# A change to a kernel

A Trainium2 kernel in raw Bass. Each change is traced through the code before it is run; then its result is given, and at the end why.

## The inputs

The reference program's inputs, by name, type and shape:

~~~text
x: float32 [3125, 256]
src: int32 [50000]
dst: int32 [50000]
edge_attr_64: float32 [50000, 64]
edge_weight: float32 [50000]
L0_gnn_W: float32 [256, 256]
L0_gnn_att_src: float32 [8, 32]
L0_gnn_att_dst: float32 [8, 32]
L0_gnn_bias: float32 [256]
L0_gnn_ln_w: float32 [256]
L0_gnn_ln_b: float32 [256]
L0_ffn_router_w: float32 [8, 256]
L0_ffn_w1: float32 [8, 256, 256]
L0_ffn_b1: float32 [8, 256]
L0_ffn_w2: float32 [8, 256, 256]
L0_ffn_b2: float32 [8, 256]
L1_gnn_W1: float32 [256, 576]
L1_gnn_b1: float32 [256]
L1_gnn_W2: float32 [256, 256]
L1_gnn_b2: float32 [256]
L1_gnn_W_ih: float32 [768, 256]
L1_gnn_b_ih: float32 [768]
L1_gnn_W_hh: float32 [768, 256]
L1_gnn_b_hh: float32 [768]
L1_ffn_router_w: float32 [32, 256]
L1_ffn_router_b: float32 [32]
L1_ffn_W1: float32 [32, 256, 64]
L1_ffn_b1: float32 [32, 64]
L1_ffn_W2: float32 [32, 64, 256]
L1_ffn_b2: float32 [32, 256]
L2_gnn_weight: float32 [256, 256]
L2_gnn_bias: float32 [256]
L2_ffn_Wr: float32 [256, 8]
L2_ffn_br: float32 [8]
L2_ffn_W1: float32 [8, 256, 256]
L2_ffn_b1: float32 [8, 256]
L2_ffn_g1: float32 [8, 256]
L2_ffn_be1: float32 [8, 256]
L2_ffn_m1: float32 [8, 256]
L2_ffn_v1: float32 [8, 256]
L2_ffn_W2: float32 [8, 256, 256]
L2_ffn_b2: float32 [8, 256]
L2_ffn_g2: float32 [8, 256]
L2_ffn_be2: float32 [8, 256]
L2_ffn_m2: float32 [8, 256]
L2_ffn_v2: float32 [8, 256]
L2_ffn_Wo: float32 [8, 256, 256]
L2_ffn_bo: float32 [8, 256]
L3_gnn_c1_w1: float32 [256, 256]
L3_gnn_c1_b1: float32 [256]
L3_gnn_c1_w2: float32 [256, 256]
L3_gnn_c1_b2: float32 [256]
L3_gnn_c1_g: float32 [256]
L3_gnn_c1_b: float32 [256]
L3_gnn_bn1_g: float32 [256]
L3_gnn_bn1_b: float32 [256]
L3_gnn_c2_w1: float32 [256, 256]
L3_gnn_c2_b1: float32 [256]
L3_gnn_c2_w2: float32 [256, 256]
L3_gnn_c2_b2: float32 [256]
L3_gnn_c2_g: float32 [256]
L3_gnn_c2_b: float32 [256]
L3_gnn_bn2_g: float32 [256]
L3_gnn_bn2_b: float32 [256]
L3_ffn_gate_w: float32 [256, 16]
L3_ffn_gate_b: float32 [16]
L3_ffn_w1: float32 [16, 256, 512]
L3_ffn_b1: float32 [16, 512]
L3_ffn_w2: float32 [16, 512, 256]
L3_ffn_b2: float32 [16, 256]
L3_ffn_gamma: float32 [256]
L3_ffn_beta: float32 [256]
~~~

## The kernel

This version passes the check below. Parts that the changes do not touch are left out, as marked.

~~~python
# ... lines 1 to 3 stand in the diff
F32 = mybir.dt.float32
I32 = mybir.dt.int32
BF16 = mybir.dt.bfloat16
ALU = mybir.AluOpType
ACT = mybir.ActivationFunctionType
AX = mybir.AxisListType.X
N, D, E = 3125, 256, 50000
P = 125
NB = N // P
K = D // 128
EC = E // P
NT = (E + NB * 127) // 128 + 1
NT += -NT % 32
SLOTS = NT * 128
G = 8
GROUPS = NT // G
U = 4
HEADS, HC = 8, 32
ED = 64
CH = 4
# ... lines 24 to 27 left out
XG = D + 8
def chunk_blocks(c):
    return range(CH * c, min(CH * c + CH, NB))
class Chain:
    def __init__(self, eng, sem, base=0):
        self.eng, self.sem, self.base, self.n = eng, sem, base, 0
        self.meanwhile = None
    def step(self, ins):
        ins.then_inc(self.sem, 1)
        self.n += 1
    def sync(self):
        self.eng.wait_ge(self.sem, self.base + self.n)
    def link(self, ins):
        self.step(ins)
        if self.meanwhile:
            self.meanwhile()
        self.sync()
    def loop(self, i, per):
        body = Chain(self.eng, self.sem, self.base + self.n + i * per)
# ... lines 47 to 59 left out
def phase(nc, name):
    with nc.cleanup_on_exit(), ExitStack() as ctx:
        def sb(what, shape, dt=F32):
            return ctx.enter_context(nc.sbuf_tensor(f"{name}_{what}", shape, dt))
        def sem(what):
            return nc.alloc_semaphore(f"{name}_{what}")
        yield sb, sem
def bc(ap, n):
    return ap.unsqueeze(2).to_broadcast([ap.shape[0], ap.shape[1], n])
def bc_mid(ap, n):
    return ap.unsqueeze(1).to_broadcast([ap.shape[0], n, ap.shape[1]])
# ... lines 71 to 80 left out
def place_vectors():
    place, tile, at = {}, 0, 0
    for name, e, f in VECTORS:
        rows = e * f // 128
        if at + rows > 128:
            tile, at = tile + 1, 0
# ... lines 87 to 89 left out
TURNED = [("L1_gnn_W1", 256, 576), ("L0_ffn_router_w", 8, 256)]
# ... lines 91 to 100 left out
AG = 4
AR = 6
ER = 3
def turning(nc, S, A, sb, names):
    natural = {n: sb(n, [128, -(-r // 128), c]) for n, r, c in names}
    turned = {n: sb(n + "_t", [128, -(-c // 128), r]) for n, r, c in names}
    loads, jobs, stores = [], [], []
    for n, r, c in names:
# ... lines 109 to 112 left out
        for a in range(-(-r // 128)):
            for b in range(-(-c // 128)):
                rows, cols = min(128, r - a * 128), min(128, c - b * 128)
# ... lines 116 to 124 left out
class Ranking:
    def __init__(self, S, sb, sem, name, bank, addr, blk):
        self.name, self.bank, self.addr, self.blk = name, bank, addr, blk
        self.key = sb(f"{name}_key", [P, EC])
        self.counted, self.based, self.step = sem(f"{name}_counted"), sem(f"{name}_based"), sem(f"{name}_step")
        self.ge = S.acc[:].rearrange("p t c -> p (t c)").bitcast(BF16)[:, 0:(NB + 1) * EC]\
            .rearrange("p (b e) -> p b e", e=EC)
        self.onehot = S.xn[:].rearrange("p t c -> p (t c)").bitcast(BF16)[:, 0:NB * EC]\
# ... lines 133 to 142 left out
    def dve(self, dve, S, T, meanwhile=None):
        ch = Chain(dve, self.step)
        ge, onehot = self.ge, self.onehot
# ... lines 146 to 195 left out
        self.ch = ch
    def blocks(self, dve, S, T):
        ch = self.ch
# ... lines 199 to 204 left out
    RING = 3
    def __init__(self, S, A, sb, sem):
        self.S, self.A = S, A
        self.addr, self.blk = sb("edge_slot", [P, SC], I32), S.local["src"]
        self.stage, self.pad = sb("edge_stage", [P, self.RING, SG, EW]), sb("edge_pad", [P, EW])
        self.loaded = [sem(f"edge_rows_in{r}") for r in range(self.RING)]
        self.scattered = [sem(f"edge_rows_out{r}") for r in range(self.RING)]
        self.pads_out, self.go = sem("edge_pads_out"), sem("edge_go")
        self.groups, self.columns = 0, 0
# ... lines 214 to 249 left out
def front(nc, S, A, scatter, gat):
    place, ntiles = place_vectors()
    S.column = {name: tile * 128 + at for name, (tile, at, _) in place.items()}
    AGROUPS = EC // AG
    a_src, node, most = gat.a_src, gat.node, gat.most
    with phase(nc, "front") as (sb, sem):
        vec = sb("vec", [128, ntiles, 128])
        turned, loads, jobs, stores = turning(nc, S, A, sb, TURNED)
        vec_zero, consts, pads_set = sem("vec_zero"), sem("consts"), sem("pads_set")
        keys_in, loaded, blocks_turned, blocks_copied, stored = (
            sem(x) for x in ("keys_in", "loaded", "blocks_turned", "blocks_copied", "stored"))
# ... lines 261 to 267 left out
        T = Tables()
        T.one_t, T.ones_p, T.before = sb("one_t", [128, EC]), sb("ones_p", [P, 128]), sb("before", [P, P])
        T.iota_t, T.pad_no = sb("iota_t", [128, NT]), sb("pad_no", [P, PADC])
        T.count, T.total, T.free = sb("count", [P, NB]), sb("total", [128, NB]), sb("free", [128, NB])
        T.tiles_i, T.tiles = sb("tiles_i", [128, NB], I32), sb("tiles", [128, NB])
# ... lines 273 to 276 left out
        src = Ranking(S, sb, sem, "src", 6, scatter.addr, scatter.blk)
# ... lines 278 to 282 left out
        stage = back[0:P, 0:EC, :]
# ... lines 284 to 297 left out
        NW = 5
        work = sb("work", [P, NW, D])
# ... lines 300 to 511 left out
def layer_norm(nc, S, name, turn=True):
# ... lines 513 to 515 left out
        dve_step, var_ready, root_ready = sem("dve_step"), sem("var_ready"), sem("root_ready")
        normed, turned, emptied = sem("blocks_normed"), sem("blocks_turned"), sem("banks_emptied")
# ... lines 518 to 550 left out
def inverse_root(ch, dve, S, src, eps, var, root, inv, var_ready, root_ready, n=1):
# ... lines 552 to 559 left out
class Group:
    def __init__(self, n, slot, turn, least):
        self.n, self.slot, self.turn, self.least = n, slot, turn, least
    def tiles(self):
        return bass.ds(self.n * G, G)
    def next(self):
        return Group(self.n + 1, (self.slot + 1) % U, self.turn + (self.slot + 1) // U, self.least + 1)
    def previous(self):
        return Group(self.n - 1, (self.slot - 1) % U, self.turn + (self.slot - 1) // U, self.least - 1)
    def since(self, back):
        assert isinstance(self.n, int) or self.least >= back
        return self.least >= back
    def tile_since(self, t, back):
        assert isinstance(self.n, int) or self.least * G + t >= back
        return self.least * G + t >= back
def pipeline(eng, *stages, groups=GROUPS):
    def step(i, g):
        for lag, stage in stages:
            n = U * i + (g - lag)
            if not isinstance(i, int):
                stage(Group(n, (g - lag) % U, i + (g - lag) // U, 2 * U + g - lag))
            elif 0 <= n < groups:
                stage(Group(n, n % U, n // U, n))
# ... lines 583 to 590 left out
def gather_groups(pool, ends, table, rows, free, gathered, go, after=None):
# ... lines 592 to 602 left out
def rows_in(q):
    return (q.turn + 1) * 16 * G
def one_hots(dve, S, q, onehot, local, selected):
    dve.tensor_tensor(onehot[:, q.slot % onehot.shape[1]], bc_mid(S.iota[:, 0:P], G), bc(local[:, q.tiles()], P),
                      ALU.is_equal).then_inc(selected, 1)
def even_turn(q):
    return (q.n // 2 + 1) * 16 if isinstance(q.n, int) else (q.turn * (U // 2) + q.slot // 2 + 1) * 16
def accumulate(dve, S, q, ids, width, banks, summed, added, tiles=range(G)):
    for t in tiles:
        b = ids.of(q, t)
        dve.wait_ge(summed, q.n * G + t + 1)
        if q.tile_since(t, 1):
            dve.wait_ge(added, q.n * G + t)
        here = S.acc[:, bass.ds(b, 1), 0:width].rearrange("p a c -> p (a c)")
        dve.tensor_tensor(here, here, S.ps[0:P, t % banks, 0:width], ALU.add).then_inc(added, 1)
def turn(pe, S, q, bank, onehot_b, selected, turned, turned_out, banks=2):
    pe.wait_ge(selected, q.n + 1)
    if q.since(banks):
        pe.wait_ge(turned_out, 2 * (q.n - banks + 1))
    for t in range(G):
        ins = pe.transpose(S.ps[:, bank + q.slot % banks, :].bitcast(BF16)[0:P, t * 128:(t + 1) * 128],
                           onehot_b[:, q.slot % 2, t, :], S.ident_b[:])
    ins.then_inc(turned, 1)
def widen(act, S, q, bank, onehot_b, onehot, onehot_t, turned, turned_out, banks=2):
    act.wait_ge(turned, q.n + 1)
    act.copy(onehot_t[:, q.slot % 2],
             S.ps[:, bank + q.slot % banks, :].bitcast(BF16)[0:P, :].rearrange("p (t e) -> p t e", e=128))\
        .then_inc(turned_out, 1)
    act.copy(onehot[:, q.slot], onehot_b[:, q.slot % 2]).then_inc(turned_out, 1)
class BlockIds:
    def __init__(self, nc, eng, blk):
        self.nc, self.engine, self.blk = nc, eng.engine, blk
    def of(self, q, t):
        if t == 0:
            _, self.values = self.nc.values_load_multi_w_load_instructions(
                self.blk[0:1, q.tiles()], engines=[self.engine], min_val=0, max_val=NB - 1,
                skip_runtime_bounds_check_because="the sort counts the starts of blocks 1 to NB - 1 that lie at or "
                                                  "below the tile, so the id lies in 0 to NB - 1")
        return self.values[t]
# ... lines 642 to 651 left out
def gat(nc, S, A, tables, edges):
    ends, local, blk = S.end["dst"], S.local["dst"], S.blk["dst"]
# ... lines 654 to 656 left out
    with phase(nc, "gat") as (sb, sem):
        dve_step = sem("dve_step")
        ch = Chain(None, dve_step)
        gathered = [sem(f"max_gathered{u}") for u in range(U)]
        go, far_ready, masked, rounded, spread, reduced, merged = (
            sem(f"max_{x}") for x in ("go", "far_ready", "masked", "rounded", "spread", "reduced", "merged"))
        with nc.Block() as block, ExitStack() as ctx:
            def mb(what, shape, dt=F32):
                return ctx.enter_context(nc.sbuf_tensor(f"gat_{what}", shape, dt))
# ... lines 666 to 692 left out
                    def stage(q):
                        dve.wait_ge(spread, q.n * G + t + 1)
                        k = 2 * (t % 4)
                        dve.tensor_reduce(red[:, q.slot, t, :],
                                          S.ps[0:P, k:k + 2, :].rearrange("p k (h e) -> p (k h) e", e=128),
                                          AX, ALU.max).then_inc(reduced, 1)
                    return stage
                def merge(t):
                    def stage(q):
                        b = ids.of(q, t)
                        dve.wait_ge(reduced, q.n * G + t + 1)
                        if q.tile_since(t, 1):
                            dve.wait_ge(merged, q.n * G + t)
                        here = at_block(most, b)
                        dve.tensor_tensor(here, here, red[:, q.slot, t, :], ALU.max).then_inc(merged, 1)
# ... lines 708 to 729 left out
        gathered = [sem(f"gathered{u}") for u in range(U)]
        go, selected, turned, turned_out, looked_up, scoring = (
            sem(x) for x in ("go", "selected", "turned", "turned_out", "looked_up", "scoring"))
        shifted, weighted, scaled, summed, added, self_ready, self_exp, nodes_ready = (
            sem(x) for x in ("shifted", "weighted", "scaled", "summed", "added", "self_ready", "self_exp",
                             "nodes_ready"))
        with nc.Block() as block, ExitStack() as ctx:
            def mb(what, shape, dt=F32):
                return ctx.enter_context(nc.sbuf_tensor(f"gat_{what}2", shape, dt))
# ... lines 739 to 774 left out
                def scale(q):
                    dve.wait_ge(weighted, q.n + 1)
                    v = rows[:, q.slot, :, 0:D].rearrange("e t (h c) -> e t h c", h=HEADS)
                    wt = rows[:, q.slot, :, D:XG].unsqueeze(3).to_broadcast([128, G, HEADS, HC])
                    dve.tensor_tensor(v, v, wt, ALU.mult).then_inc(scaled, 1)
# ... lines 780 to 787 left out
                def weigh(q):
                    act.wait_ge(shifted, q.n + 1)
                    act.activation(rows[:, q.slot, :, D:XG], score[:, q.slot % 2], ACT.Exp).then_inc(weighted, 1)
# ... lines 791 to 796 left out
                def total(q):
                    pe.wait_ge(scaled, q.n + 1)
                    for t in range(G):
                        if q.tile_since(t, 4):
                            pe.wait_ge(added, q.n * G + t - 3)
                        pe.matmul(S.ps[0:P, t % 4, 0:XG], onehot[:, q.slot, t, :], rows[:, q.slot, t, :],
                                  start=True, stop=True).then_inc(summed, 1)
# ... lines 804 to 815 left out
        with nc.Block() as block, ExitStack() as ctx:
            stats = ctx.enter_context(nc.sbuf_tensor("gat_stats", [P, NB, 6], F32))
            mv = ctx.enter_context(nc.sbuf_tensor("gat_mv", [P, NB, 2], F32))
            var, root, inv = (ctx.enter_context(nc.sbuf_tensor(f"gat_{x}", [P, NB], F32)) for x in ("var", "root", "inv"))
# ... lines 820 to 856 left out
def expert_weights(nc, S, A, name, n, rule, weights, bias, comb, comb_t, b2=None, target=None, base=None,
                   picked=None, edges=None):
# ... lines 859 to 864 left out
        col, pair = sb("col", [P, NB]), sb("pair", [P, NB, 2])
        if picked:
            at_f, pair = picked
        dve_step, act_step = sem("dve_step"), sem("act_step")
        loaded, product, exp_ready, exp_done, combined, turned, emptied, biased, added = (
            sem(x) for x in ("loaded", "product", "exp_ready", "exp_done", "combined", "turned", "emptied",
                             "biased", "added"))
# ... lines 872 to 993 left out
        fetched, go, pe_go = sem("constants_fetched"), sem("go"), sem("pe_go")
        loaded = [sem(f"weights_loaded{h}") for h in range(2)]
        done = [sem(f"weights_used{h}") for h in range(2)]
        first, hidden, middle, hidden2, last, added, masks, masked_sem = (
            sem(x) for x in ("first", "hidden", "middle", "hidden2", "last", "added", "masks", "masked"))
# ... lines 999 to 1188 left out
    def __init__(self, function, bias, scale=None):
        self.function, self.tables = function, [bias] + ([scale] if scale else [])
    def apply(self, act, out, in_, mine):
        scale = {"scale": mine[1]} if len(mine) > 1 else {}
# ... lines 1193 to 1212 left out
def mpnn(nc, S, A):
    ends, local, blk = S.end["src"], S.local["src"], S.blk["src"]
    w1t = S.turned["L1_gnn_W1"]
    with phase(nc, "mpnn") as (sb, sem):
        own = sb("own", [P, NB, 3, D], BF16)
        loaded, product, split, out_own, out_other, stored, back_in, taken = (
            sem(x) for x in ("loaded", "product", "split", "out_own", "out_other", "stored", "back_in", "taken"))
        with nc.Block() as block, ExitStack() as ctx:
# ... lines 1221 to 1223 left out
            back = ctx.enter_context(nc.sbuf_tensor("mpnn_back", [128, NT, 2], F32))
# ... lines 1225 to 1273 left out
        gathered = [sem(f"gathered{u}") for u in range(U)]
        edges_in = [sem(f"edges_in{u}") for u in range(2)]
        (go, selected, turned, turned_out, widened, products, messages, joined, rectified, summed, added, ready) = (
            sem(x) for x in ("go", "selected", "turned", "turned_out", "widened", "products", "messages", "joined",
                             "rectified", "summed", "added", "ready"))
        with nc.Block() as block, ExitStack() as ctx:
            def mb(what, shape, dt=F32):
                return ctx.enter_context(nc.sbuf_tensor(f"mpnn_{what}", shape, dt))
# ... lines 1282 to 1305 left out
                def select(q):
                    if q.since(2):
                        dve.wait_ge(widened, q.n - 1)
                    one_hots(dve, S, q, onehot_b, local, selected)
                def message(t):
                    def stage(q):
                        half, m = t // (G // 2), t % (G // 2)
                        if m == 0:
                            dve.wait_ge(edges_in[half], 16 * (q.n + 1))
                        dve.wait_ge(products, q.n * G + t + 1)
                        v = edge[:, half, m, :]
                        dve.tensor_tensor(v, v, S.ps[:, 2 + t % PB, 0:D], ALU.add).then_inc(messages, 1)
                    return stage
                def join(half):
                    def stage(q):
                        if half == 0:
                            dve.wait_ge(gathered[q.slot], rows_in(q))
                        at = slice(half * (G // 2), (half + 1) * (G // 2))
                        dve.wait_ge(messages, q.n * G + at.stop)
                        v = rows[:, q.slot, at, 0:D]
                        dve.tensor_tensor(v, v, edge[:, half], ALU.add).then_inc(joined, 1)
# ... lines 1327 to 1389 left out
def gru(nc, S, A):
    with phase(nc, "gru") as (sb, sem):
# ... lines 1392 to 1397 left out
        (loaded, dve_step, turned, turned_out, aggregated, agg_out, gates, gates_out, sig, cand, tanh) = (
            sem(x) for x in ("loaded", "dve_step", "turned", "turned_out", "aggregated", "agg_out", "gates",
                             "gates_out", "sigmoids", "candidates", "tanhs"))
        with nc.Block() as block:
# ... lines 1402 to 1453 left out
            def _(act):
                for s in range(NB + 4):
                    if s < NB:
# ... lines 1457 to 1461 left out
                        act.copy(degree[:, s % 2, :], S.ps[0:1, s % 2, K * P:(K + 1) * P]).then_inc(turned_out, 1)
# ... lines 1463 to 1506 left out
def ffn1(nc, S, A):
    n = 32
    with phase(nc, "ffn1") as (sb, sem):
# ... lines 1510 to 1512 left out
        with phase(nc, "ffn1m") as (sb2, sem2):
            comb_b = sb2("comb_b", [n, N], BF16)
            sel = sb2("sel", [n, n // 2, 128], BF16)
            steps, zeroed, ready = sem2("steps"), sem2("zeroed"), sem2("ready")
            with nc.Block() as block:
# ... lines 1518 to 1526 left out
                def _(dve):
                    dve.tensor_copy(comb_b[:], comb_t[:]).then_inc(ready, 1)
                    dve.wait_ge(ready, 1)
# ... lines 1530 to 1532 left out
            def last(e):
                v = A["L1_ffn_W2"].rearrange("(q j) h d -> q (j h) d", j=2)
                pick = v[bass.ds(e, 1)] if not isinstance(e, int) else v[e:e + 1]
                return pick.rearrange("a p d -> p a d")
            experts(nc, S, "experts1", n // 2, first, None, last, 128,
                    Layer(ACT.Relu, (S.pcol, S.column["L1_ffn_b1"])), None, comb, S.acc, masked=(sel, comb_b))
            with nc.Block() as block:
                @block.vector
# ... lines 1541 to 1560 stand in the diff
    c.link(tt(s2, s2, rd, ALU.mult))
    c.link(ts(s, s2, 1e-18, None, ALU.max))
    def series():
        c.link(ts(s2m, s2, 0.05, None, ALU.min))
        c.link(ts(r1, s2m, 1.0 / 11, None, ALU.mult))
        c.link(stt(r1, r1, 1.0 / 9, s2m, ALU.add, ALU.mult))
# ... lines 1567 to 1581 left out
    c.link(ts(m, p, -1.0, 1.0, ALU.mult, ALU.add))
    c.link(dve.reciprocal(m, m))
    c.link(stt(p, p, 1.0, m, ALU.add, ALU.mult))
    ask(ACT.Ln, p, p, 1.0, last_of_series)
    c.link(stt(r2, p, 0.5, m, ALU.mult, ALU.mult))
    c.link(tt(r2, r2, r1, ALU.subtract))
# ... lines 1588 to 1596 stand in the diff
    c.link(ts(r1, s2m, 1.0 / 11, None, ALU.mult))
    for k in (9, 7, 5, 3):
        c.link(stt(r1, r1, 1.0 / k, s2m, ALU.add, ALU.mult))
    c.link(ts(r1, r1, 1.0, None, ALU.add))
    c.link(ts(p, s, 1.0 - 2.0 ** -23, None, ALU.min))
    c.link(ts(m, p, -1.0, 1.0, ALU.mult, ALU.add))
    c.link(dve.reciprocal(m, m))
    c.link(stt(p, p, 1.0, m, ALU.add, ALU.mult))
    ask(ACT.Ln, p, p, 1.0)
    c.link(dve.reciprocal(m, s))
    c.link(stt(r2, p, 0.5, m, ALU.mult, ALU.mult))
    c.link(tt(r2, r2, r1, ALU.subtract))
    c.link(ts(m, s2, 0.04, None, ALU.is_gt))
    c.link(tt(r2, r2, m, ALU.mult))
# ... lines 1611 to 1766 stand in the diff
        v, cols = sb("v", [P, NB, D]), sb("cols", [P, 18, NB])
        uT = sb("uT", [128, 2, K, P])
        junk = sb("junk", [P, D])
        tiny = sb("tiny", [P, 12])
        loaded, u_ready, turned, turned_out, product, emptied = (
            sem(x) for x in ("loaded", "u_ready", "turned", "turned_out", "product", "emptied"))
        jobs = []
        with nc.Block() as block:
# ... lines 1775 to 1780 left out
            def _(dve):
                ch = Chain(dve, dve_step)
                tt, ts, stt = dve.tensor_tensor, dve.tensor_scalar, dve.scalar_tensor_tensor
                acc = S.acc[:, :, 0:D]
                x2, V, Y, X, n2, n1, c1, c2, rd, p, m, un, pn, at, g, s2m, r1, r2 = (cols[:, k, :] for k in range(18))
                def ask(func, out, in_, scale):
                    jobs.append((func, out, in_, scale))
                    dve.sem_inc(act_ask, 1)
                    dve.wait_ge(act_done, len(jobs))
                def dots(out, a, b):
                    for t in range(NB):
                        ch.link(dve.tensor_tensor_reduce(junk[:], a[:, t, :], b[:, t, :], 1.0, 0.0, ALU.mult, ALU.add,
                                                         out[:, t:t + 1]))
# ... lines 1794 to 1809 left out
                def combine(out, a, b):
# ... lines 1811 to 1813 left out
                    for t in range(NB):
                        bt = b[:, t, :] if b is not bias else bias[:]
                        ch.step(stt(out[:, t, :], bt, c2[:, t:t + 1], out[:, t, :], ALU.mult, ALU.add))
                    ch.sync()
                def scale(y, by):
# ... lines 1819 to 1831 stand in the diff
                ch.link(tt(g, g, un, ALU.mult))
                ask(ACT.Tanh, g, g, 0.5)
                ch.link(dve.reciprocal(m, un))
                ch.link(tt(g, g, m, ALU.mult))
                scale(acc, g)
                dots(V, S.xn, acc)
# ... lines 1838 to 1886 left out
            def _(act):
                for n, (func, out, in_, scale) in enumerate(jobs[:4]):
                    act.wait_ge(act_ask, n + 1)
                    act.activation(out, in_, func, scale=scale).then_inc(act_done, 1)
# ... lines 1891 to 1896 left out
                for n, (func, out, in_, scale) in enumerate(jobs[4:]):
                    act.wait_ge(act_ask, 4 + n + 1)
                    act.activation(out, in_, func, scale=scale).then_inc(act_done, 1)
# ... lines 1900 to 1920 left out
def ffn2(nc, S, A):
    n = 8
    with phase(nc, "ffn2") as (sb, sem):
# ... lines 1924 to 1927 left out
        with phase(nc, "ffn2a") as (sb2, sem2):
            tmp = sb2("tmp", [128, 2, 3, 2 * n])
            dve_step, ask, done = sem2("dve_step"), sem2("ask"), sem2("done")
            with nc.Block() as block:
# ... lines 1932 to 1937 left out
                def _(dve):
                    ch = Chain(dve, dve_step)
                    for l in range(2):
                        b, g, be, m, var = (S.pcol[:, S.column[f"L2_ffn_{x}{l + 1}"]:S.column[f"L2_ffn_{x}{l + 1}"] + 2 * n]
                                            for x in ("b", "g", "be", "m", "v"))
                        bias, scale = aff[:, l, 0, :], aff[:, l, 1, :]
# ... lines 1944 to 1962 left out
def column_norm(ch, dve, src, stats, mv, sem_ask, sem_done, count, eps, gamma, beta, tmp, affine):
    for k in range(K):
        for c in range(NCHUNK):
            at = CH * c * P
# ... lines 1967 to 1981 left out
def hyperconv(nc, S, A, n, hT):
    ends, local, blk = S.end["dst"], S.local["dst"], S.blk["dst"]
# ... lines 1984 to 2022 left out
            def mb(what, shape, dt=F32):
                return ctx.enter_context(nc.sbuf_tensor(f"conv{n}_{what}", shape, dt))
# ... lines 2025 to 2033 left out
                def select(q):
                    if q.since(U):
                        dve.wait_ge(weighted, (q.n - U + 1) * G)
                    dve.tensor_copy(wts[:, q.slot], S.edge_w[:, q.tiles()]).then_inc(selected, 1)
                    dve.tensor_tensor(onehot_b[:, q.slot], bc_mid(S.iota[:, 0:P], G), bc(local[:, q.tiles()], P),
                                      ALU.is_equal).then_inc(selected, 1)
# ... lines 2040 to 2044 left out
                def weigh(q):
                    act.wait_ge(selected, 2 * q.n + 2)
                    if q.since(U):
                        act.wait_ge(summed, (q.n - U + 1) * G)
                    for t in range(G):
                        act.activation(weight_of[:, q.slot, t, :], onehot_b[:, q.slot, t, :], ACT.Copy,
                                       scale=wts[:, q.slot, t:t + 1]).then_inc(weighted, 1)
# ... lines 2052 to 2054 left out
                def total(q):
                    pe.wait_ge(gathered[q.slot], rows_in(q))
                    for t in range(G):
                        pe.wait_ge(weighted, q.n * G + t + 1)
                        if q.since(1):
                            pe.wait_ge(added, q.n * G + t - 7)
                        pe.matmul(S.ps[0:P, t, 0:D], weight_of[:, q.slot, t, :], rows[:, q.slot, t, :],
                                  start=True, stop=True).then_inc(summed, 1)
# ... lines 2063 to 2066 left out
            def mb(what, shape, dt=F32):
                return ctx.enter_context(nc.sbuf_tensor(f"conv{n}_{what}", shape, dt))
# ... lines 2069 to 2153 left out
def sort_picks(nc, S, A, key, expert_of, node_of, pick_of, w2, w2_in):
    PC, T = 2 * NB, PICK_TILES
    HALF = NE3 // 2
# ... lines 2157 to 2251 left out
def picked_experts(nc, S, A, expert_of, node_of, pick_of, w2, w2_in):
# ... lines 2253 to 2255 left out
    with phase(nc, "mlp") as (sb, sem):
# ... lines 2257 to 2275 left out
        with nc.Block() as block:
# ... lines 2277 to 2285 left out
            def _(pool):
                def gather(q):
# ... lines 2288 to 2292 left out
                    pool.indirect_dma_start(
                        out=rows[:, q.slot, :], out_offset=None, in_=S.rows_b,
                        in_offset=bass.IndirectOffsetOnAxis(ap=gi[:, q.slot, 0:1], axis=0)).then_inc(gathered[q.slot], 16)
# ... lines 2296 to 2355 left out
            def _(dve):
                def fetch(q):
# ... lines 2358 to 2360 left out
                    dve.tensor_copy(bias[:, q.slot, :],
                                    S.pcol[:, bass.ds(e * KF + first_bias, KF)]).then_inc(bias_in, 1)
                def evacuate(q):
                    dve.wait_ge(second, q.n + 1)
                    if q.since(U):
                        dve.wait_ge(stored[q.slot], q.turn * 16)
                    dve.tensor_copy(y[:, q.slot, :], S.ps[:, 4 + q.slot % 2, 0:D]).then_inc(evacuated, 1)
                run(dve, (0, fetch), (2, evacuate))
def ffn3(nc, S, A, out):
    n = NE3
    with phase(nc, "ffn3") as (sb, sem):
        at_f, pair = sb("experts_of", [P, NB, 2]), sb("weights_of", [P, NB, 2])
# ... lines 2373 to 2383 left out
        with phase(nc, "weigh") as (sb2, sem2):
            z = sb2("z", [P, NB, 2, D])
            loaded, weighed = sem2("loaded"), sem2("weighed")
            with nc.Block() as block:
# ... lines 2388 to 2393 left out
                def _(dve):
                    dve.wait_ge(loaded, 16)
                    for j in range(2):
                        if j:
                            dve.wait_ge(weighed, NB)
                        for t in range(NB):
                            dve.scalar_tensor_tensor(S.acc[:, t, 0:D], z[:, t, j, :], pair[:, t, j:j + 1],
                                                     S.acc[:, t, 0:D], ALU.mult, ALU.add).then_inc(weighed, 1)
                    dve.wait_ge(weighed, 2 * NB)
    with phase(nc, "final") as (sb, sem):
# ... lines 2404 to 2406 left out
        loaded, dve_step, var_ready, root_ready, finished, stored = (
            sem(x) for x in ("loaded", "dve_step", "var_ready", "root_ready", "finished", "stored"))
        with nc.Block() as block:
            @block.sync
            def _(sp):
# ... lines 2412 to 2414 left out
                sp.dma_start(out.rearrange("(t p) c -> p t c", p=P), S.x[:]).then_inc(stored, 16)
                sp.wait_ge(stored, 16)
# ... lines 2417 to 2429 left out
                ch.link(dve.tensor_tensor(S.x[:], S.x[:], y, ALU.add))
                dve.sem_inc(finished, 1)
def plan(nc, S, A, out):
    return [
        lambda: up_to_messages(nc, S, A),
        lambda: layer_norm(nc, S, "ln2"),
# ... lines 2436 to 2442 stand in the diff
        lambda: layer_norm(nc, S, "ln6"),
        lambda: hypergraph(nc, S, A),
        lambda: layer_norm(nc, S, "ln7"),
        lambda: ffn3(nc, S, A, out),
    ]
def build(nc, A, out):
    S = Shared()
    with ExitStack() as ctx:
        def sb(name, shape, dt=F32):
            return ctx.enter_context(nc.sbuf_tensor(name, shape, dt))
# ... lines 2453 to 2488 left out
~~~

## The check

Each version is built for the chip and then run in the instruction-level simulator with its race detector on. The run must end, and the outputs must be finite and agree with the reference within bounds. A version can fail by a data race, a semaphore race, a deadlock, NaN or inf, wrong values, a read of memory that it has not written, or a refusal by the build. The simulator fills memory that was never written with NaN and refuses most reads of bytes that still belong to an earlier tile.

## Change 1, to the kernel above

~~~diff
--- before.py
+++ after.py
@@ -1,3 +1,4 @@
+import itertools
 from contextlib import ExitStack, contextmanager
 import concourse.bass as bass
 from concourse import mybir
@@ -1541,20 +1542,20 @@
                 def _(dve):
                     ch = Chain(dve, steps)
                     ch.link(dve.scalar_tensor_tensor(S.x[:], S.acc[:, :, 0:D], 0.0, S.x[:], ALU.max, ALU.add))
-def coefficients(c, dve, b, X, Y, V, w, ask):
+def coefficients(c, dve, b, X, Y, V, w, own_share, ask):
     tt, ts, stt = dve.tensor_tensor, dve.tensor_scalar, dve.scalar_tensor_tensor
     den, rd, A, B, s2, s2m, r1, s, p, m, r2, cw, large = (b(k) for k in range(13))
-    c.step(stt(A, V, -2.0, Y, ALU.mult, ALU.add))
+    c.step(stt(A, V, 2.0, Y, ALU.mult, ALU.subtract))
     c.step(ts(B, X, -1.0, 1.0, ALU.mult, ALU.add))
     c.link(tt(den, X, Y, ALU.mult))
-    c.step(tt(s2, A, X, ALU.add))
+    c.step(tt(s2, X, A, ALU.subtract))
     c.link(stt(den, V, -2.0, den, ALU.mult, ALU.add))
     c.step(ts(rd, den, 1.0, MIN_NORM, ALU.add, ALU.max))
     c.step(ts(s2, s2, 0.0, None, ALU.max))
     c.link(ts(den, den, 1.0, 0.0, ALU.add, ALU.max))
     c.step(ts(cw, B, MIN_NORM, None, ALU.max))
     c.link(dve.reciprocal(rd, rd))
-    c.step(ts(A, A, 1.0, None, ALU.add))
+    c.step(ts(own_share, A, -1.0, None, ALU.add))
     c.link(tt(den, den, rd, ALU.mult))
     c.step(tt(cw, cw, w, ALU.mult))
     c.link(tt(s2, s2, den, ALU.mult))
@@ -1588,9 +1589,6 @@
     c.link(tt(r2, r2, large, ALU.mult))
     c.link(tt(r1, r1, r2, ALU.add))
     c.link(tt(cw, cw, r1, ALU.mult))
-    c.step(stt(A, A, -1.0, cw, ALU.mult, ALU.mult))
-    c.link(tt(B, B, cw, ALU.mult))
-    return A, B
 def artanh_ratio(c, dve, s2, s, s2m, r1, p, m, r2, ask):
     tt, ts, stt = dve.tensor_tensor, dve.tensor_scalar, dve.scalar_tensor_tensor
     c.link(ts(s2m, s2, 0.05, None, ALU.min))
@@ -1611,156 +1609,218 @@
     c.link(tt(r1, r1, r2, ALU.add))
 def hyperbolic(nc, S, A):
     ends, local, blk = S.end["dst"], S.local["dst"], S.blk["dst"]
-    FILL_EVERY = 2
-    COEF = 41
+    W = 2 * G
+    NS = NT // W
+    RING = 3
+    COEF = 38
     with phase(nc, "hyp") as (sb, sem):
-        dve_step, act_ask, act_done = sem("dve_step"), sem("act_ask"), sem("act_done")
+        dve_step = sem("dve_step")
         ch = Chain(None, dve_step)
         with ExitStack() as ctx:
-            nodes = ctx.enter_context(nc.sbuf_tensor("hyp_nodes", [P, NB, D + 8], F32))
+            nodes = ctx.enter_context(nc.sbuf_tensor("hyp_nodes", [P, NB, D + 1], F32))
             junk = ctx.enter_context(nc.sbuf_tensor("hyp_junk", [128, 2, D], F32))
             stored, filled = sem("stored"), sem("filled")
             with nc.Block() as block:
                 @block.sync
                 def _(sp):
                     sp.wait_ge(filled, 1)
-                    sp.dma_start(S.rows.rearrange("(t p) c -> p t c", p=P), nodes[:]).then_inc(stored, 16)
+                    sp.dma_start(S.rows_c.rearrange("(t p) c -> p t c", p=P), nodes[:]).then_inc(stored, 16)
                     sp.wait_ge(stored, 16)
                 @block.vector
                 def _(dve):
                     ch.eng = dve
                     ch.step(dve.memset(S.acc[:], 0.0))
-                    ch.step(dve.tensor_copy(nodes[:, :, 0:D], S.xn[:]))
-                    ch.link(dve.memset(nodes[:, :, D:], 0.0))
+                    ch.link(dve.tensor_copy(nodes[:, :, 0:D], S.xn[:]))
                     for t in range(NB):
                         ch.link(dve.tensor_tensor_reduce(junk[0:P, t % 2, :], S.xn[:, t, :], S.xn[:, t, :], 1.0, 0.0,
                                                          ALU.mult, ALU.add, nodes[:, t, D:D + 1]))
                     ch.sync()
                     dve.sem_inc(filled, 1)
-            gathered = [sem(f"gathered{u}") for u in range(U)]
-            (go, selected, turned, turned_out, looked_up, dotted, ready, scaled, summed, added,
-             coef_step) = (
-                sem(x) for x in ("go", "selected", "turned", "turned_out", "looked_up", "dotted",
-                                 "coefs_ready", "scaled", "summed", "added", "coef_step"))
+            gathered = [sem(f"gathered{u}") for u in range(2 * RING)]
+            (go, selected, turned, opened, looked_up, columns_in, dotted, own_in, act_ask, act_done, coef_step, ready,
+             weighed, summed, added) = (
+                sem(x) for x in ("go", "selected", "turned", "opened", "looked_up", "columns_in", "dotted", "own_in",
+                                 "act_ask", "act_done", "coef_step", "coefs_ready", "weighed", "summed", "added"))
             jobs = []
             with nc.Block() as block, ExitStack() as ctx2:
                 def mb(what, shape, dt=F32):
                     return ctx2.enter_context(nc.sbuf_tensor(f"hyp_{what}", shape, dt))
-                rows = mb("rows", [128, U, G, XG])
-                onehot_b, onehot = mb("onehot_b", [128, 2, G, P], BF16), mb("onehot", [128, U, G, P])
-                onehot_t = mb("onehot_t", [P, 2, G, 128])
-                X, V = mb("X", [128, 2, G]), mb("V", [128, 2, G])
-                Y, wts = mb("Y", [128, 2, G]), mb("wts", [128, 2, G])
-                cols = mb("cols", [128, 2, 13, G])
-                LB = 3
+                rows = mb("rows", [128, RING, W, D + 1])
+                onehot_b = mb("onehot_b", [128, RING, W, P], BF16)
+                room = S.xT[:].rearrange("p k n -> p (k n)")
+                weight_of = room[:, 0:W * P].rearrange("p (t e) -> p t e", e=P)
+                onehot_t = room[0:P, W * P:W * (P + 128)].rearrange("p (t e) -> p t e", e=128)
+                X, V = mb("X", [128, 2, W]), mb("V", [128, 2, W])
+                Y, wts = mb("Y", [128, 2, W]), mb("wts", [128, 2, W])
+                cols = mb("cols", [128, 2, 13, W])
+                LB = 4
+                def bank_of(t):
+                    return S.ps[:, 4 + t % LB, 0:D + 1]
+                def blocks_of(eng, k):
+                    _, values = nc.values_load_multi_w_load_instructions(
+                        blk[0:1, k * W:(k + 1) * W], engines=[eng.engine], min_val=0, max_val=NB - 1,
+                        skip_runtime_bounds_check_because="the sort counts the starts of blocks 1 to NB - 1 that lie at "
+                                                          "or below the tile, so the id lies in 0 to NB - 1")
+                    return values
                 @block.gpsimd
                 def _(pool):
-                    gather_groups(pool, ends, S.rows, rows, summed, gathered, go)
+                    for n in range(GROUPS):
+                        u, k = n % (2 * RING), n // 2
+                        if n >= 2 * RING:
+                            pool.wait_ge(summed, (n - 2 * RING + 1) * G)
+                        for t in range(G):
+                            pool.indirect_dma_start(
+                                out=rows[:, k % RING, (n % 2) * G + t, :], out_offset=None, in_=S.rows_c,
+                                in_offset=bass.IndirectOffsetOnAxis(ap=ends[:, n * G + t:n * G + t + 1], axis=0))\
+                                .then_inc(gathered[u], 16)
                 @block.vector
                 def _(dve):
-                    ids = BlockIds(nc, dve, blk)
-                    def columns(q):
-                        h = q.slot % 2
-                        dve.wait_ge(gathered[q.slot], rows_in(q))
-                        dve.tensor_copy(wts[:, h], S.edge_w[:, q.tiles()]).then_inc(dotted, 1)
-                        dve.tensor_copy(Y[:, h], rows[:, q.slot, :, D]).then_inc(dotted, 1)
-                    def dot(q, t):
-                        h = q.slot % 2
-                        dve.wait_ge(looked_up, q.n * G + t + 1)
-                        src = S.ps[:, 5 + t % LB, 0:D + 1]
-                        dve.tensor_copy(X[:, h, t:t + 1], src[:, D:D + 1]).then_inc(dotted, 1)
-                        if t >= 2:
-                            dve.wait_ge(dotted, 2 * (q.n * (G + 1) + t))
-                        elif q.since(1):
-                            dve.wait_ge(dotted, 2 * (q.n * (G + 1) + t - 1))
-                        dve.tensor_tensor_reduce(junk[:, t % 2, :], src[:, 0:D], rows[:, q.slot, t, 0:D],
-                                                 1.0, 0.0, ALU.mult, ALU.add, V[:, h, t:t + 1]).then_inc(dotted, 1)
-                    def coefs(q):
-                        h = q.slot % 2
-                        add = [lambda t=t: accumulate(dve, S, q.previous(), ids, D + 1, 4, summed, added, [t])
-                               for t in range(G)] if q.since(1) else []
-                        more = not isinstance(q.n, int) or q.n + 1 < GROUPS
-                        dots = [lambda t=t: dot(q.next(), t) for t in range(G)] if more else []
-                        gaps = iter(add[:4] + dots[:LB] + add[4:] + dots[LB:])
+                    def select(k):
+                        if k >= RING:
+                            dve.wait_ge(turned, 2 * (k - RING + 1))
+                            dve.wait_ge(weighed, (k - RING + 1) * W)
+                        dve.tensor_tensor(onehot_b[:, k % RING], bc_mid(S.iota[:, 0:P], W),
+                                          bc(local[:, k * W:(k + 1) * W], P), ALU.is_equal).then_inc(selected, 1)
+                    def columns(k):
+                        for u in range(2):
+                            dve.wait_ge(gathered[(2 * k + u) % (2 * RING)], 16 * G * (k // RING + 1))
+                        dve.tensor_copy(wts[:, k % 2], S.edge_w[:, k * W:(k + 1) * W]).then_inc(columns_in, 1)
+                        dve.tensor_copy(Y[:, k % 2], rows[:, k % RING, :, D]).then_inc(columns_in, 1)
+                    def dot(k, t):
+                        n = k * W + t
+                        dve.wait_ge(own_in, n + 1)
+                        if n >= 2:
+                            dve.wait_ge(dotted, n - 1)
+                        dve.tensor_tensor_reduce(junk[:, t % 2, :], bank_of(t)[:, 0:D], rows[:, k % RING, t, 0:D],
+                                                 1.0, 0.0, ALU.mult, ALU.add, V[:, k % 2, t:t + 1]).then_inc(dotted, 1)
+                    def add(k, t, b):
+                        n = k * W + t
+                        dve.wait_ge(summed, n + 1)
+                        if n >= 1:
+                            dve.wait_ge(added, n)
+                        here = S.acc[:, bass.ds(b, 1), 0:D + 1].rearrange("p a c -> p (a c)")
+                        dve.tensor_tensor(here, here, S.ps[0:P, t % 2, 0:D + 1], ALU.add).then_inc(added, 1)
+                    def coefs(k):
+                        h = k % 2
+                        sums = [lambda t=t, b=b: add(k - 1, t, b) for t, b in enumerate(blocks_of(dve, k - 1))] \
+                            if k >= 1 else []
+                        dots = [lambda t=t: dot(k + 1, t) for t in range(W)] if k + 1 < NS else []
+                        gaps = iter([work for pair in itertools.zip_longest(sums, dots) for work in pair if work])
                         def fill():
                             work = next(gaps, None)
                             if work:
                                 work()
-                        def fill_some():
-                            if c.n % FILL_EVERY == 0:
-                                fill()
-                        c = Chain(dve, coef_step, q.n * COEF)
-                        c.meanwhile = fill_some
+                        c = Chain(dve, coef_step, k * COEF)
+                        c.meanwhile = fill
                         asked = [0]
                         def ask(func, out, in_, scale, gap):
-                            if isinstance(q.n, int) and q.n < 2:
+                            if k < 2:
                                 jobs.append((func, out, in_, scale))
                             asked[0] += 1
                             dve.sem_inc(act_ask, 1)
                             gap()
-                            dve.wait_ge(act_done, q.n * 3 + asked[0])
-                        dve.wait_ge(dotted, 2 * (q.n + 1) * (G + 1))
-                        if more:
-                            columns(q.next())
-                        al, be = coefficients(c, dve, lambda k: cols[:, h, k, :], X[:, h], Y[:, h], V[:, h], wts[:, h],
-                                              ask)
-                        c.link(dve.tensor_copy(rows[:, q.slot, :, D], al))
+                            dve.wait_ge(act_done, k * 3 + asked[0])
+                        dve.wait_ge(columns_in, 2 * (k + 1))
+                        dve.wait_ge(dotted, (k + 1) * W)
+                        dve.wait_ge(own_in, (k + 1) * W)
+                        if k + 1 < NS:
+                            columns(k + 1)
+                        coefficients(c, dve, lambda j: cols[:, h, j, :], X[:, h], Y[:, h], V[:, h], wts[:, h],
+                                     rows[:, k % RING, :, D], ask)
                         dve.sem_inc(ready, 1)
                         for work in gaps:
                             work()
                         assert c.n == COEF, c.n
-                    def first_dots(q):
-                        if isinstance(q.n, int) and q.n == 0:
-                            columns(q)
-                            for t in range(G):
-                                dot(q, t)
-                    pipeline(dve, (0, lambda q: one_hots(dve, S, q, onehot_b, local, selected)),
-                             (0, first_dots), (1, coefs))
-                    accumulate(dve, S, Group(GROUPS - 1, (GROUPS - 1) % U, GROUPS // U, GROUPS - 1), ids, D + 1, 4,
-                               summed, added)
+                    select(0)
+                    columns(0)
+                    for t in range(W):
+                        dot(0, t)
+                    for k in range(NS):
+                        if k + 1 < NS:
+                            select(k + 1)
+                        coefs(k)
+                    for t, b in enumerate(blocks_of(dve, NS - 1)):
+                        add(NS - 1, t, b)
                 @block.scalar
                 def _(act):
-                    def answer(q):
-                        h = q.slot % 2
-                        for n, (func, out, in_, scale) in enumerate(jobs[3 * h:3 * h + 3]):
-                            act.wait_ge(act_ask, q.n * 3 + n + 1)
-                            act.activation(out, in_, func, scale=scale).then_inc(act_done, 1)
-                        act.wait_ge(ready, q.n + 1)
-                        for t in range(G):
-                            v = rows[:, q.slot, t, 0:D]
-                            act.activation(v, v, ACT.Copy, scale=cols[:, h, 3, t:t + 1]).then_inc(scaled, 1)
-                    pipeline(act, (0, lambda q: widen(act, S, q, 4, onehot_b, onehot, onehot_t, turned, turned_out, 1)),
-                             (1, answer))
+                    def open_half(k, half):
+                        act.wait_ge(turned, 2 * k + half + 1)
+                        if k >= 1:
+                            act.wait_ge(looked_up, (k - 1) * W + (half + 1) * G)
+                        act.copy(onehot_t[:, half * G:(half + 1) * G, :],
+                                 S.ps[:, 2 + half, :].bitcast(BF16)[0:P, :].rearrange("p (t e) -> p t e", e=128))\
+                           .then_inc(opened, 1)
+                    def own(k, t):
+                        n = k * W + t
+                        act.wait_ge(looked_up, n + 1)
+                        act.copy(X[:, k % 2, t:t + 1], bank_of(t)[:, D:D + 1]).then_inc(own_in, 1)
+                    def weigh(k, t):
+                        if t == 0:
+                            act.wait_ge(ready, k + 1)
+                        if k >= 1:
+                            act.wait_ge(summed, (k - 1) * W + t + 1)
+                        act.activation(weight_of[:, t, :], onehot_b[:, k % RING, t, :], ACT.Copy,
+                                       scale=cols[:, k % 2, 11, t:t + 1]).then_inc(weighed, 1)
+                    def answer(k, n):
+                        func, out, in_, scale = jobs[3 * (k % 2) + n]
+                        act.wait_ge(act_ask, k * 3 + n + 1)
+                        act.activation(out, in_, func, scale=scale).then_inc(act_done, 1)
+                    answers = {3: 0, 5: 1, 9: 2}
+                    for half in range(2):
+                        open_half(0, half)
+                    for t in range(W):
+                        own(0, t)
+                    for k in range(NS):
+                        if k + 1 < NS:
+                            for half in range(2):
+                                open_half(k + 1, half)
+                        for t in range(W):
+                            if k >= 1:
+                                weigh(k - 1, t)
+                            if k + 1 < NS:
+                                own(k + 1, t)
+                            if t in answers:
+                                answer(k, answers[t])
+                    for t in range(W):
+                        weigh(NS - 1, t)
                 @block.tensor
                 def _(pe):
-                    ids = BlockIds(nc, pe, blk)
-                    def look_up(tiles):
-                        def stage(q):
-                            if tiles[0] == 0:
-                                pe.wait_ge(turned_out, 2 * q.n + 2)
-                            for t in tiles:
-                                b = ids.of(q, t)
-                                if t >= LB:
-                                    pe.wait_ge(dotted, 2 * (q.n * (G + 1) + t - LB + 2))
-                                elif q.since(1):
-                                    before = t + LB if t + 2 * LB >= G else t + 2 * LB
-                                    pe.wait_ge(dotted, 2 * (q.n * (G + 1) - (G + 1) + before + 2))
-                                pe.matmul(S.ps[:, 5 + t % LB, 0:D + 1], onehot_t[:, q.slot % 2, t, :],
-                                          nodes[:, bass.ds(b, 1), 0:D + 1].rearrange("p a c -> p (a c)"),
-                                          start=True, stop=True).then_inc(looked_up, 1)
-                        return stage
-                    def total(tiles):
-                        def stage(q):
-                            for t in tiles:
-                                pe.wait_ge(scaled, q.n * G + t + 1)
-                                if q.tile_since(t, 4):
-                                    pe.wait_ge(added, q.n * G + t - 3)
-                                pe.matmul(S.ps[0:P, t % 4, 0:D + 1], onehot[:, q.slot, t, :],
-                                          rows[:, q.slot, t, 0:D + 1], start=True, stop=True).then_inc(summed, 1)
-                        return stage
-                    pipeline(pe, (0, lambda q: turn(pe, S, q, 4, onehot_b, selected, turned, turned_out, 1)),
-                             (2, total(range(4))), (0, look_up(range(LB))),
-                             (2, total(range(4, G))), (0, look_up(range(LB, G))))
+                    def turn_half(k, half):
+                        if half == 0:
+                            pe.wait_ge(selected, k + 1)
+                        if k >= 1:
+                            pe.wait_ge(opened, 2 * (k - 1) + half + 1)
+                        for t in range(G):
+                            ins = pe.transpose(S.ps[:, 2 + half, :].bitcast(BF16)[0:P, t * 128:(t + 1) * 128],
+                                               onehot_b[:, k % RING, half * G + t, :], S.ident_b[:])
+                        ins.then_inc(turned, 1)
+                    def look_up(k, t, b):
+                        n = k * W + t
+                        if t % G == 0:
+                            pe.wait_ge(opened, 2 * k + t // G + 1)
+                        if n >= LB:
+                            pe.wait_ge(dotted, n - LB + 1)
+                        pe.matmul(bank_of(t), onehot_t[:, t, :],
+                                  nodes[:, bass.ds(b, 1), :].rearrange("p a c -> p (a c)"),
+                                  start=True, stop=True).then_inc(looked_up, 1)
+                    def total(k, t):
+                        n = k * W + t
+                        pe.wait_ge(weighed, n + 1)
+                        if n >= 2:
+                            pe.wait_ge(added, n - 1)
+                        pe.matmul(S.ps[0:P, t % 2, 0:D + 1], weight_of[:, t, :], rows[:, k % RING, t, :],
+                                  start=True, stop=True).then_inc(summed, 1)
+                    for k in range(-1, NS + 1):
+                        new = k + 1 < NS
+                        if new:
+                            for half in range(2):
+                                turn_half(k + 1, half)
+                            blocks = blocks_of(pe, k + 1)
+                        for t in range(W):
+                            if k >= 1:
+                                total(k - 1, t)
+                            if new:
+                                look_up(k + 1, t, blocks[t])
     with phase(nc, "hypn") as (sb, sem):
         dve_step, act_ask, act_done = sem("dve_step"), sem("act_ask"), sem("act_done")
         w, bias = sb("w", [128, K, D]), sb("bias", [P, D])
@@ -1819,13 +1879,14 @@
                     for t in range(NB):
                         ch.step(ts(y[:, t, :], y[:, t, :], by[:, t:t + 1], None, ALU.mult))
                     ch.sync()
+                dots(x2, S.xn, S.xn)
+                ch.link(ts(g, x2, -1.0, 1.0, ALU.mult, ALU.add))
+                scale(acc, g)
                 for t in range(NB):
                     ch.step(stt(acc[:, t, :], S.xn[:, t, :], S.acc[:, t, D:D + 1], acc[:, t, :], ALU.mult, ALU.add))
                 ch.sync()
                 dots(n2, acc, acc)
-                dots(x2, S.xn, S.xn)
                 norm(un, n2, p, m)
-                ch.link(ts(g, x2, -1.0, 1.0, ALU.mult, ALU.add))
                 ch.link(ts(g, g, MIN_NORM, None, ALU.max))
                 ch.link(dve.reciprocal(g, g))
                 ch.link(ts(g, g, 2.0, MIN_NORM, ALU.mult, ALU.max))
@@ -2436,7 +2497,7 @@
         lambda: mpnn(nc, S, A),
         lambda: layer_norm(nc, S, "ln3"),
         lambda: ffn1(nc, S, A),
-        lambda: layer_norm(nc, S, "ln4"),
+        lambda: layer_norm(nc, S, "ln4", turn=False),
         lambda: hyperbolic(nc, S, A),
         lambda: layer_norm(nc, S, "ln5"),
         lambda: ffn2(nc, S, A),
~~~

### Trace

1. The hunks, in order.
- Import of `itertools`.
- `coefficients`: sign of A flipped, new operand `own_share`, final step and link and the `return` removed.
- `hyperbolic`, first block: `nodes` becomes D + 1 wide and is stored to `S.rows_c`.
- `hyperbolic`, main block: super-groups of W = 16 tiles, `RING` = 3; `rows`, `onehot_b`, views `weight_of` and `onehot_t` in `S.xT`; PSUM banks 0-1 (sums), 2-3 (transposes), 4-7 (look-ups); semaphores `gathered[0..5]`, `opened`, `columns_in`, `own_in`, `weighed` and others; all four engine programs rewritten.
- `hypn`: x2 and g computed earlier, `scale(acc, g)` added.
- `plan`: ln4 with `turn=False`.

2. Constants. E = 50000 and NB = 25 give (50000 + 3175) // 128 + 1 = 416 tiles, already a multiple of 32. So GROUPS = 52 and NS = 26.
`COEF`: `coefficients` loses one step and one link, and the link copying `al` goes, so 41 − 3 = 38. This agrees.

3. Space. Old per-partition bytes: rows 33792, onehot_b 4000, onehot 16000, onehot_t 8192, small columns 256 + 832, in total 63072. New: 49344 + 12000 + 512 + 1664 = 63520. `nodes` shrinks by 25·7·4 = 700, so the net is 252 bytes less.
The views take 16·253 = 4048 words of `S.xT`, whose declaration is left out; K·N would be 6250. The declaration of `S.rows_c` is left out too.

4. Gather. Group n writes half n % 2 of slot (n // 2) % 3, and its predecessor there is group n − 6. `pool.wait_ge(summed, (n - 2 * RING + 1) * G)` covers that group's totals. `columns` waits for 16·8·(k // 3 + 1), which is the full count of eight DMAs for each turn. The Trainium skill's DMA page says only the full 16 of each DMA means that its data landed; the next turn's DMAs on one semaphore start only after the totals, hence after this wait. Closed.

5. PSUM. Can ACT and DVE meet in a look-up bank? `own` reads `bank_of(t)[:, D:D + 1]`, and `dot` first has `dve.wait_ge(own_in, n + 1)`, so the reads are sequential. PE reuses the bank after `dve`'s dot n − 4 through `pe.wait_ge(dotted, n - LB + 1)`. Banks 0-1 are reused after `added >= n - 1`, which is add n − 2. Banks 2-3 are reused after `opened >= 2 * (k - 1) + half + 1`. No collision of the kind that the PSUM page warns of is left.

6. Reused SBUF. `select(3)` waits `turned >= 2` and `weighed >= 16`, so both readers of tile set 0 are done. `open_half(k, half)` waits for look-ups of k − 1 in that half. `weigh(k, t)` waits for total (k − 1, t). `own(k + 1, t)` overwrites the X half that `coefs(k - 1)` read; ACT has passed `act.wait_ge(ready, k)` in `weigh(k - 1, 0)` by then. `cols` index 11 is `cw` in the unpacking order. These close.

7. `own_share` writes `rows[:, k % RING, :, D]`. The `Y` copy of that column was waited for by `columns_in >= 2 * (k + 1)`, and dots read only 0:D. PE reads it after `ready`, `weighed`. Closed.

8. Order between DVE gaps and ACT answers. `link` calls `self.meanwhile()` each time, here `fill`, with no throttle: one entry of `gaps` per link. Links before the first `ask` in `coefficients`: den = X·Y (1), den with V (2), den clamp (3), reciprocal rd (4), den·rd (5), s2·den (6), s2·rd (7), s from s2 (8). The printed lines up to there hold no `ask`; the asks come from `def series()` onwards, partly left out.

9. Middle trip, k = 10. `gaps` is add(9,0), dot(11,0), add(9,1), dot(11,1), … Eight links use add and dot for t = 0 to 3. ACT issues weigh(9,t), own(11,t) for t = 0 to 3 and then `answer(10, 0)`, as `answers = {3: 0, 5: 1, 9: 2}`. Every one of the eight works depends on ACT work placed before that answer. The total for t = 3 wants `added` through add(9,1), which is done. The first ask is reached exactly.

10. First trip, k = 0: is the count still right? `sums` is `[]`, since `if k >= 1` fails. `zip_longest([], dots)` yields (None, dot) pairs, and `if work` drops the None. So `gaps` is dot(1,0), dot(1,1), dot(1,2), … with one dot per link. The first five links ask for dot(1,0) to dot(1,4), before any `dve.sem_inc(act_ask, 1)`.

11. dot(1,4): n = 16 + 4 = 20, so `dve.wait_ge(own_in, 21)`. `own_in` receives 16 from own(0,·). In ACT's k = 0 trip, after the two `open_half(1, half)`, it receives four from own(1,0) to own(1,3), giving 20. At t = 3 ACT then issues `answer(0, 0)`, whose first instruction is `act.wait_ge(act_ask, k * 3 + n + 1)`, that is `act_ask >= 1`.

12. Could someone else raise either semaphore? `own_in` is incremented only by `act.copy` in `own`. `act_ask` in this phase is incremented only by `dve.sem_inc(act_ask, 1)` inside `ask`, after link 8. DVE is stopped inside link 5 with `own_in` at 20 and wanting 21; ACT is stopped with `act_ask` at 0 and wanting 1. The ACT queue is strict FIFO by the Trainium skill's PSUM page, so own(1,4) cannot pass the wait. The cycle is closed.

13. Is the earlier startup able to reach this point? `select(0)`, `columns(0)`, then dots 0 to 15 against own(0,·) and look-ups with `dotted >= n - 3`: no ask is involved, so they run. `select(1)` has k < RING and no wait. `columns(1)` needs gather groups 2 and 3, which are unguarded since n < 6. PE turns set 1 after `opened >= 1` and 2, both already posted. So the trip reaches link 5.

14. The last trip has the mirror fault. With k = 25, `dots` is empty and the gaps are adds alone. Link 5 asks for add(24,4), which needs weigh(24,4), placed after `answer(25, 0)` on ACT. It is met later than step 11.

15. Remaining hunks. In `hypn`, `dots(x2, ...)` now precedes `scale(acc, g)`, and each uses links or a closing sync. 1 − x2 times the neighbour sum plus `S.acc[..., D]` times xn matches the moved coefficients, and g keeps 1 − x2 for its later use. Whether a reader of `S.xT` survives between ln4 and ln5 lies in omitted lines; it cannot come before the stop above.

16. Weighing. Buffer reuse and PSUM order close on explicit waits. The first fault met is the mutual wait between DVE in dot(1,4) and ACT in answer(0,0). It depends on no timing and occurs in the first `coefs` call, ahead of the mirror case at k = 25. The forecast is a deadlock.

Verdict before the run: it deadlocks (chance of passing: 3 in 100).

### Result

The version deadlocked.

~~~text
DeadlockException: Deadlock detected!
simulate(): machine quiescent with 17 timeline(s) still parked — deadlock:
  core 0 I-28141: parked on SemWait { wait: SyncWait { sync_type: semaphore, id: 122, ant_name: Some("hyp_summed"), wait_mode: sem_ge_imm, wait_value: Some(8), wait_reg: None }, receive_overhead_ns: 8 }
  core 0 I-29379: parked on SemWait { wait: SyncWait { sync_type: semaphore, id: 116, ant_name: Some("hyp_own_in"), wait_mode: sem_ge_imm, wait_value: Some(21), wait_reg: None }, receive_overhead_ns: 11 }
  core 0 I-37317: parked on SemWait { wait: SyncWait { sync_type: semaphore, id: 117, ant_name: Some("hyp_act_ask"), wait_mode: sem_ge_imm, wait_value: Some(1), wait_reg: None }, receive_overhead_ns: 8 }
[cut]
~~~

## Trying a fix

Steps 10 to 12 found it: `hyp_own_in` 21 is dot(1,4), `hyp_act_ask` 1 is answer(0,0); `hyp_summed` 8 is the gather of group 6; the rest is cut. Empty partners must stay as idle gaps, which also mends step 14's k = 25.

~~~diff
--- before.py
+++ after.py
@@ -1706,5 +1706,5 @@
                             if k >= 1 else []
                         dots = [lambda t=t: dot(k + 1, t) for t in range(W)] if k + 1 < NS else []
-                        gaps = iter([work for pair in itertools.zip_longest(sums, dots) for work in pair if work])
+                        gaps = iter([work for pair in itertools.zip_longest(sums, dots) for work in pair])
                         def fill():
                             work = next(gaps, None)
@@ -1730,5 +1730,6 @@
                         dve.sem_inc(ready, 1)
                         for work in gaps:
-                            work()
+                            if work:
+                                work()
                         assert c.n == COEF, c.n
                     select(0)
~~~

With the holes kept, eight links reach only t = 3 on every trip, so the first and last follow the order of the middle trips. `fill` already skips a None, and the closing loop now does. `COEF`, space and buffers are untouched. The second and third asks rest partly on left-out lines, where more than 12 or 20 earlier links would stop DVE again; values in `hypn` are also untested. A pass is likely. Chance of passing: 83 in 100.

The patched version passed the check.

The pass confirms the cause and shows that the links on left-out lines, which the forecast held against the 12 and 20 that the printed `answers` allows, do not bring the stop back; it was not run on a chip. The patch cures the fault: it adds no wait and only moves work within DVE's program. On the first and last trips every other gap stays idle, so some dots or adds move to later links or behind `ready`. The effect at k = 25 was not tested alone.

## Why change 1 failed

The rule comes from the code: DVE and ACT each run their program in order, so a wait must not need work queued behind a wait of the other engine that only later work of the waiting engine can meet.

Before the change, DVE copied X itself in `dot`, and ACT ran `widen` for the next group and all scaling for the previous one ahead of a group's answers. No filler then needed ACT work that stood behind a pending answer.

A chip would hang as well (not run): the Trainium skill's PSUM page calls ScalarE and VectorE queues strict FIFO, and its hang page names unsatisfiable semaphore waits as a cause.

The trace in hindsight. The forecast was right. Steps 10 to 12 decided it; the message prints the two awaited values, though not the count of 20 that step 11 reached.

Step 9's "The first ask is reached exactly" and the end of step 8 lean on left-out lines after `def series()`; the verdict needs only the printed links before it. Steps 3 and 15 leave `S.xT`, its readers and `S.rows_c` open; the failing run built, gathered from `S.rows_c` and looked up through `S.xT`, but stopped too early to test the rest, while the patched version, with these lines unaltered, met no fault there in the simulator.

Step 14's second fault, add(24,4) behind `answer(25, 0)` at k = 25, was never reached by the failing run; the patched version lacks it, since without the filter `gaps` keeps the `None` that `zip_longest` yields for each missing dot.

To carry over. When filler work from two lists is interleaved against a fixed answer order on another engine, run the first and last trips, where one list is empty, and check that filtering out blanks does not pull work ahead of the ask whose answer precedes its producer.
